# A change to a kernel

A Trainium2 kernel in raw Bass. Each change is traced through the code before it is run; then its result is given, and at the end why.

## The inputs

From the reference program:

~~~python
kernel_name = 'mk_gnn_preln_d2_gnn_r16_8c8140'
~~~

The reference program's inputs, by name, type and shape:

~~~text
x: float32 [6250, 128]
src: int32 [200000]
dst: int32 [200000]
edge_attr_16: float32 [200000, 16]
L0_gnn_Ws: float32 [5, 128, 128]
L0_gnn_Wes: float32 [5, 16, 128]
L0_gnn_a_srcs: float32 [5, 128]
L0_gnn_a_dsts: float32 [5, 128]
L0_gnn_a_edges: float32 [5, 128]
L0_gnn_biases: float32 [5, 128]
L0_gnn_mid_ws: float32 [3, 128, 128]
L1_gnn_theta_w: float32 [128, 128]
L1_gnn_phi_w: float32 [128, 128]
L1_gnn_fc1_w: float32 [128, 128]
L1_gnn_bn0_g: float32 [128]
L1_gnn_bn0_b: float32 [128]
L1_gnn_bn1_g: float32 [128]
L1_gnn_bn1_b: float32 [128]
~~~

## The kernel

This version passes the check below. Parts that the changes do not touch are left out, as marked.

~~~python
import math
from contextlib import ExitStack
import numpy as np
import concourse.bass as bass
from concourse import mybir
ALU = mybir.AluOpType
ACT = mybir.ActivationFunctionType
AX = mybir.AxisListType
F32 = mybir.dt.float32
BF16 = mybir.dt.bfloat16
I32 = mybir.dt.int32
U32 = mybir.dt.uint32
P = 128
G = 4
GE = G * P
RING = 16
TURN = 2 * RING
UN = 8
# ... lines 19 to 31 left out
def at(i):
    return slice(i, i + 1) if isinstance(i, int) else bass.ds(i, 1)
def span(start, size):
    return slice(start, start + size) if isinstance(start, int) else bass.ds(start, size)
def past(i, n):
    return i >= n if isinstance(i, int) else True
def software_pipeline(eng, n, unroll, stages, begin=None):
    low, high = min(o for o, _ in stages), max(o for o, _ in stages)
    first = -(-(unroll - low) // unroll)
    last = (n - high) // unroll
    def step(turn, k):
        if begin is not None:
            begin(turn * unroll + k)
        for offset, stage in stages:
# ... lines 46 to 48 left out
    for j in range(-high, first * unroll):
        step(j // unroll, j % unroll)
    if last > first:
        with eng.Fori(first, last) as turn:
            for k in range(unroll):
                step(turn, k)
    for j in range(max(last, first) * unroll, n - low):
        step(j // unroll, j % unroll)
def staged_pipeline(eng, unroll, stages, begin):
    first = min(low - offset for offset, _, low, _ in stages)
    last = max(high - offset for offset, _, _, high in stages)
    def live_in(turn):
        live = []
        for n, (offset, _, low, high) in enumerate(stages):
            a, b = max(low - offset, turn * unroll), min(high - offset, (turn + 1) * unroll)
# ... lines 64 to 68 left out
    def step(turn, k, live):
        if live is None and not first <= turn * unroll + k < last:
            return
        begin(turn * unroll + k)
        for n, (offset, stage, low, high) in enumerate(stages):
            i = turn * unroll + (k + offset)
            if n in live if live is not None else low <= i < high:
                stage(i, (k + offset) % unroll)
    turn, end = first // unroll, -(-last // unroll)
    while turn < end:
        live, after = live_in(turn), turn + 1
# ... lines 80 to 88 left out
        turn = after
def gnn_kernel(nc, x, src, dst, edge_attr_16, Ws, Wes, a_srcs, a_dsts, a_edges, biases, mid_ws,
# ... lines 91 to 94 left out
    L = Ws.shape[0]
# ... lines 96 to 99 left out
    NQ = -(-E // GE)
    LAST = E - (NQ - 1) * GE
    NG = -(-(NQ + NB - 1) // UN) * UN
    NGP = 4
    NR = NGP * P
    PREP = NG - NB + 1
    DVE_LAG, ACT_LAG, ROWS = 4, 7, 456
    ORDER_DVE, ORDER_ACT = PREP + DVE_LAG + 2, PREP + ACT_LAG + 3
# ... lines 108 to 118 left out
    assert PREP % UN == 0 and ORDER_ACT + NB <= ROWS <= NR
    assert NG + 8 <= NR and NB < 64 and QT <= P and LAST % G == 0 and UN == BATCH
    assert ET % (2 * CH) == 0 and P % ED == 0 and CQ * G * ED == GE and NQ % CQ
    TW = P + 3
    TABLE_PARTS = max(p for p in range(1, 9) if NB % p == 0)
    PB = NB // TABLE_PARTS
    LANE_BITS = 7
    QUAD_BITS = 9
    assert 1 << QUAD_BITS == GE and RING & (RING - 1) == 0
    betas = [math.log(THETA / (i + 1) + 1.0) for i in range(mid_ws.shape[0])]
    src_dram = nc.dram_tensor("sources_by_quad", [NTURN * RING * GE], I32, kind="Internal").ap()
    sorted_dram = nc.dram_tensor("ends_by_block", [E, 2], F32, kind="Internal").ap()
    sorted_attr_dram = nc.dram_tensor("attributes_by_block", [E, ED], F32, kind="Internal").ap()
    row_dram = nc.dram_tensor("group_table", [NR, 6], I32, kind="Internal").ap()
    done_dram = nc.dram_tensor("groups_done", [NR], I32, kind="Internal").ap()
    base_dram = nc.dram_tensor("group_bases", [NR], F32, kind="Internal").ap()
    fresh_dram = nc.dram_tensor("group_opens_quad", [NR], F32, kind="Internal").ap()
# ... lines 136 to 141 stand in the diff
    with ctx:
        def sb(name, shape, dt=F32):
            return ctx.enter_context(nc.sbuf_tensor(name, shape, dt))
        def sem(name):
            return ctx.enter_context(nc.semaphore(name))
# ... lines 147 to 177 left out
        group_base = sb("group_base", [P, NG])
# ... lines 179 to 186 left out
        other_lane = sb("other_lane", [P, UN, G * P], BF16)
        u_edge = sb("u_edge", [P, 2, G])
        work = sb("work", [P, 8, GE])
        hot = sb("hot", [P, 2, GE])
        edge_dst = sb("edge_dst", [P, UN, G])
# ... lines 192 to 194 left out
        rescale = sb("rescale", [P, UN, 1])
# ... lines 196 to 201 left out
        spare = other_lane[:, :, :].rearrange("p r e -> p (r e)").bitcast(F32).rearrange("p (r e) -> p r e", e=GE)
# ... lines 203 to 212 left out
        quad_dst_i = late[0:QT, 6600:6600 + NGP * GE].rearrange("p (t e) -> p t e", t=NGP).bitcast(I32)
        quad_dst_f = late[0:QT, 0:NGP * GE].rearrange("p (t e) -> p t e", t=NGP)
        beside = 2 * ET + 15 * P
        before, ones = acc_flat[:, beside:beside + P], acc_flat[:, beside + P:beside + 2 * P]
# ... lines 217 to 219 left out
        fresh_of = late[:, NB * P + NQ * 6:NB * P + NQ * 6 + NG]
        keep_of = acc_flat[:, 0:NG]
# ... lines 222 to 225 left out
        no_node = rows_flat[0:RING, 6100:6100 + (NTURN * RING * GE - E) // RING].bitcast(I32)
        assert 6600 >= 2 * ET + 14 * P and (NTURN * RING * GE - E) % RING == 0
# ... lines 228 to 274 left out
        lanes_hot = sem("lanes_hot")
# ... lines 276 to 293 left out
        slot_free = sem("slot_free")
        u_made = sem("u_made")
        logits_made = sem("logits_made")
# ... lines 297 to 339 left out
        feat_landed = [sem(f"feat_landed{i}") for i in range(8)]
# ... lines 341 to 356 left out
        def stand_alone(eng, name):
            eng.sem_inc(waited[name], 1)
        IN_RANGE = "the tables' entries are counts of quads and blocks, clamped where they are made"
        def group_row(eng, r):
            _, (quad, slot, block, late_block) = nc.values_load_multi_w_load_instructions(
# ... lines 362 to 365 left out
            return quad, below(slot, RING), below(block, NB), below(late_block, NB)
        arrivals = {}
        def arrival_of(eng, quad, q0):
# ... lines 369 to 372 left out
            eng.reg_alu(named, quad, q0 + 1, ALU.add)
            eng.reg_alu(least, named, 1, ALU.max)
            return least
        def group_words(eng, r, low, high):
            _, words = nc.values_load_multi_w_load_instructions(
                group_rows[0:1, at(r), low:high].rearrange("a g w -> a (g w)"), engines=(eng.engine,),
                min_val=0, max_val=NQ - 1, skip_runtime_bounds_check_because=IN_RANGE)
            return [nc.s_assert_within(w, min_val=0, max_val=n - 1, skip_runtime_bounds_check_because=IN_RANGE)
                    for w, n in zip(words, (NQ, RING, NB, NB, NB, NB)[low:high])]
# ... lines 382 to 561 left out
        def load_chunks(sp):
            def load(i, k, turn):
                if past(i, 2):
                    sp.wait_ge(scattered[k], 32 * CH * turn)
                t = span(i * CH, CH)
                stand_alone(sp, "sp")
# ... lines 568 to 574 left out
        def make_slots(dve):
            c = Chain(dve, slot_chain)
            with dve.Fori(0, NB) as b:
                Chain(dve, slot_count, b).link(
                    nc.vector.tensor_scalar(out=hit_f, in0=hi_f, scalar1=lane_row[0:EP, at(b)], scalar2=None,
                                            op0=ALU.is_equal, op1=ALU.add, accum_out=cnt[:, at(b)]))
                stand_alone(dve, "dve")
            dve.wait_ge(slot_counted, 1)
            c.link(nc.vector.tensor_copy(total, bank[6][:, 64:64 + NB]))
            c.link(nc.vector.tensor_tensor_scan(ends_e, ones_nb, total, 0.0, ALU.mult, ALU.add))
# ... lines 585 to 587 left out
            with dve.Fori(0, NB) as b:
# ... lines 589 to 591 left out
                c.link(nc.vector.tensor_tensor_scan(run_f, hit_i, hit_i, starts_e[0:EP, at(b)], ALU.add, ALU.bypass))
                stand_alone(dve, "dve")
                c.link(nc.vector.copy_predicated(slot_f, hit_i, run_f))
                stand_alone(dve, "dve")
            def place(i, k, turn):
                if past(i, 2):
                    dve.wait_ge(scattered[k], 32 * CH * turn)
                    stand_alone(dve, "dve")
# ... lines 600 to 605 left out
        def scatter_all(pool):
            def scatter(i, k, turn):
                pool.wait_ge(chunk_made, i + 1)
                pool.wait_ge(chunk_landed[k], LANDED * (turn + 1))
                stand_alone(pool, "pool")
# ... lines 611 to 649 left out
        def prepare_rows(block, call, sources, turned, weights, evacuate, table):
# ... lines 651 to 653 left out
            def _(sp):
                to, of = table
                for part_no in range(TABLE_PARTS):
                    blocks = slice(part_no * PB, (part_no + 1) * PB)
                    sp.wait_ge(rows_copied, n0 + (part_no + 1) * PB)
                    stand_alone(sp, "sp")
                    sp.dma_start(to[:, blocks, :], of[:, blocks, :]).then_inc(table_stored, 16)
                sp.wait_ge(table_stored, 16 * TABLE_PARTS * (call + 1))
                stand_alone(sp, "sp")
# ... lines 663 to 666 left out
            def _(pe):
                def turn_rows(i, k, turn):
                    pe.wait_ge(src_made, n0 + i + 1)
                    if past(i, 2):
                        pe.wait_ge(src_copied, n0 + i - 1)
                    nc.tensor.transpose(bank[k][:, 0:P], hp[:, k, :], ident[:, :]).then_inc(src_transposed, 1)
                def project(i, k, turn):
                    pe.wait_ge(src_copied, n0 + i + 1)
                    if past(i, 2):
# ... lines 676 to 680 left out
            def _(act):
                def copy_turned(i, k, turn):
                    act.wait_ge(src_transposed, n0 + i + 1)
                    if past(i, 2):
                        act.wait_ge(rows_made, n0 + i - 1)
                    turned(hp_t[:, k, :], bank[k][:, 0:P]).then_inc(src_copied, 1)
                def copy_rows(i, k, turn):
                    act.wait_ge(rows_made, n0 + i + 1)
                    evacuate(i, bank[4 + k][:, 0:width]).then_inc(rows_copied, 1)
                software_pipeline(act, NB, 2, [(0, copy_turned), (-1, copy_rows)])
        LN_LINKS = 8
        def normalise(block, call, rows_in):
            @block.vector
            def _(dve):
# ... lines 695 to 707 left out
                c.link(nc.vector.scalar_tensor_tensor(out=sq_e, in0=half_gap, scalar=C / 4.0, in1=sq_e,
                                                      op0=ALU.mult, op1=ALU.add))
# ... lines 710 to 721 left out
        def norm_rows(call):
            def sources(dve):
                def make(i, k, turn):
                    if past(i, 2):
# ... lines 726 to 747 left out
        def stream_rows(block, layer):
            q0 = layer * NQ
            @block.sync
            def _(sp):
                def load_idx(i, k, turn):
                    if k % RING == 0 and past(i, TURN):
# ... lines 754 to 760 left out
                def open_slot(i, k, turn):
                    if past(i, RING):
                        groups = sp.value_load(done_of[0:1, at(i - RING)], min_val=1, max_val=NG)
                        sp.wait_ge(slot_free, groups + layer * NG)
                        sp.sem_inc(slots_open, 1)
                software_pipeline(sp, NQ, TURN, [(12, load_idx), (0, relay), (6, open_slot)])
                if 1 <= layer < L:
                    load_first_turns(sp)
                    sp.wait_ge(slot_free, (layer + 1) * NG)
                    sp.sem_inc(slots_open, RING)
                if layer == L - 1:
                    sp.dma_start(fresh_of, fresh_dram.rearrange("(a g) -> a g", a=1)[:, 0:NG].broadcast_to([P, NG]))\
# ... lines 773 to 779 left out
            def _(pool):
# ... lines 781 to 784 left out
                def gather(i, k, turn):
# ... lines 786 to 789 left out
                    stand_alone(pool, "pool")
# ... lines 791 to 795 left out
                software_pipeline(pool, NQ, TURN, [(0, gather)])
        def words_of(slot, word):
            return rows[:, at(slot), :].rearrange("p a (q w) -> p (a q) w", w=TW)[:, :, word]
        def quad_dst(quad):
            return dst_of[:, at(quad), :].rearrange("p a (q b) -> p (a q) b", b=1).broadcast_to([P, G, P])
        def base_of(i):
# ... lines 802 to 807 stand in the diff
        def attend(block, layer):
            g0 = layer * NG
            q0 = layer * NQ
            first, last = layer == 0, layer == L - 1
            state = hx if first else acc
            n0, m0 = (layer + 1) * NB, (layer - 1) * NB
            start0 = 0 if first else 2 + (layer - 1) * START_LINKS
            started = start0 + (2 if first else START_LINKS)
            stream_rows(block, layer)
            def again(i, n):
                return not first or past(i, n)
            def groups(*stages):
                return [(offset, stage, 0, NG) for offset, stage in stages]
            def blocks(*stages):
                return [(offset, stage, PREP, PREP + NB) for offset, stage in stages]
            @block.vector
            def _(dve):
                c = Chain(dve, start_chain, start0)
                if first:
# ... lines 827 to 842 left out
                stand_alone(dve, "dve")
                now = {}
                def fetch(j):
                    if isinstance(j, int) and j + 2 >= ROWS - 4:
                        return
                    words = group_words(dve, j + 2, 0, 4 if first else 5)
                    now["quad"], now["slot"], now["block"], now["late_block"] = words[0:4]
                    now["whole_block"] = words[-1]
                    if last and isinstance(j, int) and j == PREP:
                        dve.wait_ge(x_landed, 64)
                        bias_blocks = bias_last[:, :].rearrange("p (a c) -> p a c", a=1).broadcast_to([P, NB, P])
                        nc.vector.tensor_add(x0[:, :, :], x0[:, :, :], bias_blocks).then_inc(last_bias, 1)
# ... lines 855 to 865 stand in the diff
                        .then_inc(u_made, 1)
                def maximum(i, k):
                    r = k % 2
                    c = Chain(dve, max_chain, (g0 + i) * MAX_LINKS)
                    b = now["block"]
                    dve.wait_ge(low_made, g0 + i + 1)
                    if again(i, 2):
                        dve.wait_ge(att_t_made, g0 + i - 1)
                    nc.vector.scalar_tensor_tensor(out=sloped[:, r, :], in0=bank[r][:, :], scalar=state[:, at(b), P + 2],
                                                   in1=low_side[:, r, :], op0=ALU.add, op1=ALU.max)\
                        .then_inc(sloped_made, 1)
                    dve.wait_ge(sloped_made, g0 + i + 1)
                    if again(i, 1):
                        dve.wait_ge(max_chain, (g0 + i) * MAX_LINKS)
# ... lines 880 to 884 left out
                def keep_top(i, k):
                    dve.wait_ge(shift_made, g0 + i + 1)
                    nc.vector.tensor_scalar(out=neg_top[:, at(now["block"])], in0=neg_now[:, k % 2, :], scalar1=1.0,
                                            scalar2=None, op0=ALU.mult).then_inc(max_chain, 1)
                def accumulate(i, k):
                    b = now["late_block"]
                    dve.wait_ge(slot_free, g0 + i + 1)
                    if again(i, 1):
                        dve.wait_ge(acc_added, g0 + i)
                    of_block = acc[:, at(b), 0:P + 1].rearrange("p a c -> p (a c)")
                    ins = nc.vector.scalar_tensor_tensor(out=of_block, in0=of_block,
                                                         scalar=rescale[:, k, :], in1=bank[4 + k % 2][:, 0:P + 1],
                                                         op0=ALU.mult, op1=ALU.add)
                    if first:
# ... lines 899 to 901 left out
                def invert_weight(i, k):
                    dve.wait_ge(acc_added, g0 + i)
                    stand_alone(dve, "dve")
                    nc.vector.reciprocal(share[:, k % 2, :], acc[:, at(now["whole_block"]), 0]).then_inc(share_made, 1)
                def conv_and_start(i, k):
# ... lines 907 to 909 left out
                    stand_alone(dve, "dve")
                    nc.vector.scalar_tensor_tensor(out=hp4[:, k % 4, :], in0=rows_of(acc, b), scalar=share[:, k % 2, :],
                                                   in1=block_of(x0, b), op0=ALU.mult, op1=ALU.add)\
# ... lines 913 to 920 left out
                def add_conv(i, k):
                    b = now["whole_block"]
                    dve.wait_ge(share_made, m0 + i - PREP + 1)
                    stand_alone(dve, "dve")
                    nc.vector.scalar_tensor_tensor(out=block_of(x0, b), in0=rows_of(acc, b), scalar=share[:, k % 2, :],
                                                   in1=block_of(x0, b), op0=ALU.mult, op1=ALU.add)\
                        .then_inc(norm_chain, 1)
                def moments(i, k):
                    dve.wait_ge(norm_chain, (i - PREP) * NORM_LINKS + 1)
                    stand_alone(dve, "dve")
                    nc.vector.bn_stats(block_of(ln_stat, now["whole_block"]), block_of(x0, now["whole_block"]))\
                        .then_inc(norm_chain, 1)
                def center(i, k):
                    b = now["whole_block"]
                    dve.wait_ge(norm_chain, (i - PREP) * NORM_LINKS + 2)
                    stand_alone(dve, "dve")
                    nc.vector.tensor_scalar(out=ln_mv[:, at(b), 0], in0=ln_stat[:, at(b), 1], scalar1=ln_stat[:, at(b), 4],
                                            scalar2=-0.5, op0=ALU.add, op1=ALU.mult).then_inc(norm_chain, 1)
                if first:
                    stages = groups((0, maximum), (-4, accumulate), (0, keep_top), (2, edge_side))
                elif last:
                    stages = blocks((-DVE_LAG, invert_weight)) + groups((0, maximum)) + blocks((-DVE_LAG, add_conv)) \
                        + groups((-4, accumulate)) + blocks((-DVE_LAG, moments)) + groups((0, keep_top)) \
                        + blocks((-DVE_LAG, center)) + groups((2, edge_side))
                else:
                    stages = blocks((-DVE_LAG, invert_weight)) + groups((0, maximum)) \
                        + blocks((-DVE_LAG, conv_and_start)) + groups((-4, accumulate), (0, keep_top), (2, edge_side)) \
                        + blocks((-6, bend))
                staged_pipeline(dve, UN, stages, fetch)
                if last:
# ... lines 951 to 957 left out
                    c.link(nc.vector.scalar_tensor_tensor(out=sq_e, in0=half_gap, scalar=C / 4.0, in1=sq_e,
                                                          op0=ALU.mult, op1=ALU.add))
# ... lines 960 to 965 left out
                        nc.vector.tensor_mul(acc[:, blocks_of, 1:P + 1], acc[:, blocks_of, 1:P + 1],
                                             ln_mv[:, blocks_of, 1:2].broadcast_to([P, PB, P])).then_inc(v_scaled, 1)
                    nc.vector.tensor_mul(ln_mv[:, :, 0], ln_mv[:, :, 0], ln_mv[:, :, 1]).then_inc(means_scaled, 1)
            @block.tensor
            def _(pe):
# ... lines 971 to 976 stand in the diff
                        nc.tensor.matmul(bank[r][:, q * P:(q + 1) * P], u_edge[:, r, q:q + 1].broadcast_to([P, P]),
                                         ident[:, :], start=True, stop=False, is_transpose=True)
                        ins = nc.tensor.matmul(bank[r][:, q * P:(q + 1) * P], other_lane[:, k, q * P:(q + 1) * P],
                                               mask_ident[:, :], start=False, stop=True)
                    ins.then_inc(logits_made, 1)
                def turn_att(i, k):
                    r = k % 2
                    pe.wait_ge(att_t_made, g0 + i + 1)
                    if again(i, 2):
                        pe.wait_ge(att_made, g0 + i - 1)
# ... lines 987 to 990 left out
                def weigh(i, k):
                    r = k % 2
                    if first:
                        quad, slot, _, _ = group_row(pe, i)
                        pe.wait_ge(lanes_hot, i + 1)
                    else:
                        slot = group_word(pe, i, 1, RING)
                    pe.wait_ge(att_made, g0 + i + 1)
                    if again(i, 2):
                        pe.wait_ge(acc_added, g0 + i - 1)
                    if first:
                        for q in range(G):
                            nc.tensor.matmul(bank[4 + r][:, 2 * P:2 * P + HW], hot[:, r, q * P:(q + 1) * P],
                                             terms[:, at(quad), q, :].rearrange("p a w -> p (a w)"),
# ... lines 1005 to 1011 left out
                def turn_rows(i, k):
# ... lines 1013 to 1016 left out
                    elif layer > 1 or past(i, PREP + 1):
# ... lines 1018 to 1036 left out
                if first:
                    stages = groups((-3, weigh), (2, logits), (-1, turn_att))
                elif last:
                    stages = blocks((-7, project)) + groups((-3, weigh), (2, logits)) + blocks((-5, turn_rows)) \
                        + groups((-1, turn_att))
                else:
                    stages = blocks((-7, project)) + groups((-3, weigh)) + blocks((-6, mix_rows)) + groups((2, logits)) \
                        + blocks((-5, turn_rows)) + groups((-1, turn_att))
                staged_pipeline(pe, UN, stages, lambda j: None)
            @block.scalar
            def _(act):
                now = {}
                def fetch(j):
                    if isinstance(j, int) and j + 3 >= ROWS:
                        return
                    words = group_words(act, j + 3, 2, 3 if first else 6)
# ... lines 1053 to 1055 left out
                def low(i, k):
                    r = k % 2
                    act.wait_ge(start_chain, started)
                    act.wait_ge(logits_made, g0 + i + 1)
                    if again(i, 2):
                        act.wait_ge(sloped_made, g0 + i - 1)
                    nc.scalar.activation(low_side[:, r, :], bank[r][:, :], ACT.Identity, bias=v_low[:, at(now["block"])],
                                         scale=ATT_SLOPE).then_inc(low_made, 1)
                def exps(i, k):
                    r = k % 2
                    act.wait_ge(shift_made, g0 + i + 1)
                    if again(i, 2):
                        act.wait_ge(att_turned, g0 + i - 1)
# ... lines 1069 to 1071 left out
                def copy_att(i, k):
                    r = k % 2
                    act.wait_ge(att_turned, g0 + i + 1)
                    if again(i, 2):
                        act.wait_ge(slot_free, g0 + i - 1)
                    nc.scalar.activation(att[:, r, :], bank[2 + r][:, :], ACT.Copy).then_inc(att_made, 1)
                def hot_lanes(i, k):
                    act.wait_ge(u_made, g0 + i + 1)
                    if past(i, 2):
# ... lines 1081 to 1086 stand in the diff
                    turned = bank[6][:, 0:P]
                    if last:
                        act.wait_ge(rows_made, n0 + j - 1)
                        ins = nc.scalar.activation(hp_t2[:, r, :], turned, ACT.Copy)
                    else:
                        if layer > 1 or past(i, PREP + 2):
# ... lines 1093 to 1096 left out
                def copy_mixed(i, k):
                    j = i - PREP
                    act.wait_ge(mixed, m0 + j + 1)
                    if layer > 1 or past(i, PREP + 2):
                        act.wait_ge(mix_bent, m0 + j - 1)
                    nc.scalar.activation(mx2[:, k % 2, :], bank[6][:, P:2 * P], ACT.Copy).then_inc(mix_copied, 1)
                def copy_rows(i, k):
                    j, b = i - PREP, now["stored_block"]
                    act.wait_ge(rows_made, n0 + j + 1)
                    stand_alone(act, "act")
# ... lines 1107 to 1113 left out
                def relu_rows(i, k):
# ... lines 1115 to 1117 left out
                    stand_alone(act, "act")
                    nc.scalar.activation(hp4[:, k % 4, :], block_of(x0, b), ACT.Relu, bias=ln_mv[:, at(b), 0])\
                        .then_inc(src_made, 1)
                def store_rows(i, k):
                    b = now["stored_block"]
                    act.wait_ge(rows_copied, n0 + i - PREP + 1)
                    stand_alone(act, "act")
                    act.dma_start(tab_blocks[(layer + 1) % 2][:, at(b), 1:TW].rearrange("p a c -> p (a c)"),
                                  acc[:, at(b), 1:TW].rearrange("p a c -> p (a c)")).then_inc(rows_stored, 16)
                if last:
                    act.dma_start(x0[:, 0:NB - 1, :], x[0:(NB - 1) * P, :].rearrange("(b p) c -> p b c", p=P))\
# ... lines 1129 to 1143 stand in the diff
                        .then_inc(ln_act, 1)
        base_f, fresh_f, done_f = (counts_f[:, i, :] for i in range(3))
        crossed = ln_stat[:, :, :].rearrange("p b s -> p (b s)")[:, 0:NGP * NB].rearrange("p (j b) -> p j b", j=NGP)
        def by_group(t):
            return t.rearrange("p (a b) -> p a b", a=1).broadcast_to([P, NGP, NB])
        def by_block(t):
            return t.rearrange("p (j a) -> p j a", a=1).broadcast_to([P, NGP, NB])
        def attr_chunk(of, i):
            n = min(CQ, NQ - 1 - i * CQ)
            return n, of[i * CQ * GE:(i * CQ + n) * GE, :].rearrange("(c p q) d -> p c q d", p=P, q=G)
        def load_attributes(sp, chunks, of):
            for i in chunks:
# ... lines 1156 to 1161 left out
                if n < CQ:
                    sp.dma_start(to[0:LAST // G, n, :, :], of[(NQ - 1) * GE:E, :].rearrange("(p q) d -> p q d", q=G))\
# ... lines 1164 to 1172 left out
        with nc.Block() as block:
# ... lines 1174 to 1191 left out
            def _(sp):
# ... lines 1193 to 1205 left out
                sp.dma_start(group_base[:, :], base_dram.rearrange("(a g) -> a g", a=1)[:, 0:NG].broadcast_to([P, NG]))\
# ... lines 1207 to 1223 left out
            def _(pe):
# ... lines 1225 to 1236 left out
                def turn_attributes(i, k, turn):
# ... lines 1238 to 1240 left out
                    if past(i, 2):
                        pe.wait_ge(attr_copied, i - 1)
                    for j in range(GE // P):
# ... lines 1244 to 1246 left out
                def make_terms(i, k, turn):
                    r = k % 2
                    pe.wait_ge(attr_copied, i + 1)
                    if past(i, 2):
                        pe.wait_ge(terms_copied, i - 1)
                    for j in range(GE // P):
# ... lines 1253 to 1256 left out
                def chunks(low, high):
                    turns = low // 8
                    software_pipeline(pe, high - low, 8, [
                        (0, lambda i, k, turn: turn_attributes(i + low, k, turn + turns)),
                        (-1, lambda i, k, turn: make_terms(i + low, k, turn + turns))])
# ... lines 1262 to 1266 left out
            def _(act):
# ... lines 1268 to 1273 left out
                def copy_turned(i, k, turn):
                    act.wait_ge(attr_turned, i + 1)
                    if past(i, 2):
# ... lines 1277 to 1286 left out
            def _(dve):
# ... lines 1288 to 1296 left out
                c.link(nc.vector.tensor_scalar(out=starts_e[:, 1:SIGNS], in0=starts_e[:, 1:SIGNS], scalar1=float(E),
                                               scalar2=0.5, op0=ALU.add, op1=ALU.mult))
# ... lines 1299 to 1303 left out
                c.link(nc.vector.tensor_scalar_add(parts, ends_e, float(GE - 1)))
# ... lines 1305 to 1308 left out
                c.link(nc.vector.tensor_tensor_scan(ends, ones_nb, begun, 0.0, ALU.mult, ALU.add))
# ... lines 1310 to 1329 left out
                c.link(nc.vector.tensor_tensor(out=fresh_f, in0=quads, in1=quads_before, op=ALU.not_equal))
# ... lines 1331 to 1343 left out
                c.link(nc.vector.tensor_tensor_scan(seen, ones_nb, occupied, 0.0, ALU.mult, ALU.add))
                c.link(nc.vector.tensor_sub(gap, block_no, seen))
                c.link(nc.vector.tensor_scalar(out=late_rank, in0=seen, scalar1=seen[:, NB - 1:NB],
                                               scalar2=float(NB - 1), op0=ALU.subtract, op1=ALU.add))
# ... lines 1348 to 1387 left out
        def scale_sums(block, layer):
            @block.gpsimd
            def _(pool):
                def scale(i, k, turn):
                    if past(i, 2):
                        pool.wait_ge(own_made, layer * NB + i - 1)
                        stand_alone(pool, "pool")
# ... lines 1395 to 1397 left out
        def conv_rows(layer, finish, used):
            def sources(dve):
                def add_own(i, k, turn):
                    dve.wait_ge(part_made, layer * NB + i + 1)
                    stand_alone(dve, "dve")
                    nc.vector.scalar_tensor_tensor(out=own[:, k, :], in0=rows_of(hx, i), scalar=from_self[:, at(i)],
                                                   in1=part[:, k, :], op0=ALU.mult, op1=ALU.add)\
                        .then_inc(own_made, 1)
                def make(i, k, turn):
                    dve.wait_ge(own_made, layer * NB + i + 1)
                    if used is src_made and past(i, 2):
                        dve.wait_ge(src_transposed, (layer + 1) * NB + i - 1)
                    stand_alone(dve, "dve")
# ... lines 1411 to 1436 left out
        g0, q0 = L * NG, L * NQ
        with nc.Block() as block:
# ... lines 1439 to 1442 left out
            def _(act):
# ... lines 1444 to 1449 left out
                def fetch(j):
                    now["quad"], now["slot"], now["block"], _ = group_row(act, j + 2)
                def place_rows(i, k, turn):
                    act.wait_ge(quads_ready, arrival_of(act, now["quad"], q0))
                    if past(i, 4):
                        act.wait_ge(feat_summed, i - 3)
                    stand_alone(act, "act")
                    nc.scalar.activation(edge_dst[:, k, :], dst_of[:, at(now["quad"]), :].rearrange("p a q -> p (a q)"),
# ... lines 1458 to 1461 left out
                def place_u(i, k, turn):
                    if past(i, 2):
                        act.wait_ge(feat_summed, i - 1)
                        stand_alone(act, "act")
                    nc.scalar.activation(u_cur[:, k % 2, :], block_of(ub, now["block"]), ACT.Identity,
                                         scale=ln_mv[:, at(now["block"]), 1]).then_inc(u_placed, 1)
                def store(i, k, turn):
                    quad = group_word(act, i, 0, NQ)
                    act.wait_ge(feat_made, i + 1)
                    if past(i, 1):
                        act.wait_ge(feat_stored, 16 * i)
                    stand_alone(act, "act")
                    act.dma_start(e0_dram[:, span(quad * GE, GE)], feat[:, k % 4, :]).then_inc(feat_stored, 16)
                software_pipeline(act, NG, UN, [(2, place_rows), (0, place_u), (-2, store)], fetch)
                act.wait_ge(feat_stored, 16 * NG)
            @block.tensor
            def _(pe):
                def spread_lanes(i, k, turn):
                    r = k % 2
                    pe.wait_ge(slot_free, g0 + i + 1)
                    if past(i, 2):
# ... lines 1483 to 1488 left out
                def features(i, k, turn):
# ... lines 1490 to 1492 left out
                    if past(i, 2):
# ... lines 1494 to 1500 left out
                software_pipeline(pe, NG, UN, [(1, spread_lanes), (0, features)])
            @block.vector
            def _(dve):
# ... lines 1504 to 1506 left out
                c.link(nc.vector.tensor_scalar(out=keep_of, in0=fresh_of, scalar1=-1.0, scalar2=1.0,
                                               op0=ALU.mult, op1=ALU.add))
                c.link(nc.vector.memset(feat[:, 3, :], 0.0))
                now = {}
                def fetch(j):
                    if not isinstance(j, int) or j >= 1:
                        now["quad"] = group_word(dve, j - 1, 0, NQ)
                def one_hot(i, k, turn):
                    r = k % 2
                    dve.wait_ge(lanes_spread, i + 1)
                    if past(i, 2):
                        dve.wait_ge(feat_summed, i - 1)
                    nc.vector.tensor_scalar(out=hot_t[:, r, :], in0=bank[r][:, :], scalar1=base_of(i),
                                            scalar2=lane_col[:, :], op0=ALU.subtract, op1=ALU.is_equal)\
                        .then_inc(hot_made, 1)
                def add_to_quad(i, k, turn):
                    dve.wait_ge(feat_summed, i + 1)
                    if past(i, 1):
                        dve.wait_ge(feat_made, i)
                    if past(i, 4):
                        dve.wait_ge(feat_stored, 16 * (i - 3))
                        dve.wait_ge(feat_counted, i - 3)
                    nc.vector.scalar_tensor_tensor(out=feat[:, k % 4, :], in0=feat[:, (k - 1) % 4, :],
                                                   scalar=keep_of[:, at(i)], in1=bank[2 + k % 2][:, :],
                                                   op0=ALU.mult, op1=ALU.add).then_inc(feat_made, 1)
                def count(i, k, turn):
                    dve.wait_ge(feat_made, i + 1)
                    if past(i, 1):
                        dve.wait_ge(feat_counted, i)
                    stand_alone(dve, "dve")
                    nc.vector.bn_stats(bn_st[:, at(now["quad"]), :].rearrange("p a c -> p (a c)"), feat[:, k % 4, :])\
                        .then_inc(feat_counted, 1)
                software_pipeline(dve, NG, UN, [(1, one_hot), (0, add_to_quad), (-1, count)], fetch)
        FILL = NQ * GE / E
# ... lines 1541 to 1569 left out
        feat_in = rows_flat[:, 0:8 * GE].rearrange("p (k e) -> p k e", e=GE)
        relued = work[:, 0:4, :]
        with nc.Block() as block:
            @block.sync
            def _(sp):
                def load(i, k, turn):
                    if past(i, 8):
                        sp.wait_ge(relu_made, i - 7)
                    sp.dma_start(feat_in[:, k, :], e0_dram[:, span(i * GE, GE)]).then_inc(feat_landed[k], 16)
                software_pipeline(sp, NQ, BATCH, [(0, load)])
# ... lines 1580 to 1586 stand in the diff
                        .then_inc(relu_made, 1)
                software_pipeline(act, NQ, BATCH, [(0, relu)])
            @block.tensor
            def _(pe):
                def multiply(i, k, turn):
                    pe.wait_ge(relu_made, i + 1)
                    if past(i, 4):
# ... lines 1594 to 1608 left out
        EMPTY = (NQ * GE - E) / E
        shift_row = work[:, 2:4, :]
        with nc.Block() as block:
            @block.vector
            def _(dve):
                c = Chain(dve, bn_chain1)
                whole_moments(c, FILL)
                c.link(nc.vector.scalar_tensor_tensor(out=mean, in0=pad_y, scalar=-EMPTY, in1=mean,
                                                      op0=ALU.mult, op1=ALU.add))
                c.link(nc.vector.tensor_mul(tmp, pad_y, pad_y))
                c.link(nc.vector.scalar_tensor_tensor(out=var, in0=tmp, scalar=-EMPTY, in1=var,
                                                      op0=ALU.mult, op1=ALU.add))
# ... lines 1621 to 1638 left out
        def hots(unit, eng, name, tiles, made):
            def stage(i, k, turn):
                eng.wait_ge(c_lane, i + 1)
                if past(i, 2):
                    eng.wait_ge(c_summed, i - 1)
                stand_alone(eng, name)
# ... lines 1645 to 1649 left out
        with nc.Block() as block:
            @block.gpsimd
            def _(pool):
                software_pipeline(pool, NG, BATCH, [(0, hots(nc.gpsimd, pool, "pool", range(2, G), c_hot_late))])
            @block.sync
            def _(sp):
                def load(i, k, turn):
                    quad = group_word(sp, i, 0, NQ)
                    if past(i, 8):
                        sp.wait_ge(c_relu, i - 7)
                    sp.dma_start(feat_in[:, k, :], e0_dram[:, span(quad * GE, GE)]).then_inc(feat_landed[k], 16)
                software_pipeline(sp, NG, BATCH, [(0, load)])
# ... lines 1662 to 1668 stand in the diff
                        .then_inc(c_relu, 1)
                def relu_message(i, k, turn):
                    act.wait_ge(c_biased, i + 1)
                    if past(i, 2):
                        act.wait_ge(c_summed, i - 1)
                    nc.scalar.activation(message[:, k % 2, :], biased[:, k % 2, :], ACT.Relu).then_inc(c_msg, 1)
                software_pipeline(act, NG, BATCH, [(2, relu), (-1, relu_message)])
            @block.tensor
            def _(pe):
                def multiply(i, k, turn):
                    pe.wait_ge(c_relu, i + 1)
                    if past(i, 2):
# ... lines 1681 to 1686 left out
                def add_up(i, k, turn):
# ... lines 1688 to 1690 left out
                    if past(i, 2):
# ... lines 1692 to 1697 left out
                software_pipeline(pe, NG, BATCH, [(1, multiply), (-2, add_up)])
            @block.vector
            def _(dve):
                def add_shift(i, k, turn):
                    dve.wait_ge(c_fc, i + 1)
                    if past(i, 2):
# ... lines 1704 to 1707 left out
                def fetch(j):
                    now["quad"], _, _, now["late_block"] = group_row(dve, j + 3)
                def edge_lanes(i, k, turn):
                    nc.vector.tensor_scalar(out=edge_dst[:, k, :], in0=dst_of[:, at(now["quad"]), :].rearrange("p a q -> p (a q)"),
                                            scalar1=base_of(i), scalar2=None, op0=ALU.subtract).then_inc(c_lane, 1)
                def add_group(i, k, turn):
                    b = now["late_block"]
                    dve.wait_ge(c_summed, i + 1)
                    if past(i, 1):
# ... lines 1717 to 1719 left out
                software_pipeline(dve, NG, BATCH, [(0, add_shift), (-1, hots(nc.vector, dve, "dve", range(0, 2), c_hot)),
                                             (-3, add_group), (3, edge_lanes)], fetch)
        with nc.Block() as block:
            @block.vector
            def _(dve):
                def part_of(n):
                    blocks = slice(n * PB, (n + 1) * PB)
                    return acc[:, blocks, 1:P + 1], hx[:, blocks, 1:P + 1], x0[:, blocks, :], ub[:, blocks, :]
# ... lines 1728 to 1735 left out
                def finish(n):
                    messages, _, x1, result = part_of(n)
                    dve.wait_ge(sums_finished, n + 1)
                    nc.vector.scalar_tensor_tensor(out=result, in0=messages, scalar=0.0, in1=x1,
                                                   op0=ALU.max, op1=ALU.add).then_inc(out_made, 1)
# ... lines 1741 to 1759 left out
def kernel(**inputs):
# ... lines 1761 to 1764 left out
    for name in _INS:
        a = np.ascontiguousarray(inputs[name])
        arrays[f"in_{name}"] = a
        args.append(nc.dram_tensor(f"in_{name}", a.shape, mybir.dt.from_np(a.dtype), kind="ExternalInput").ap())
    shape = tuple(inputs['x'].shape)
    out = nc.dram_tensor("out", shape, F32, kind="ExternalOutput").ap()
# ... lines 1771 to 1773 left out
~~~

## The check

Each version is built for the chip and then run in the instruction-level simulator with its race detector on. The run must end, and the outputs must be finite and agree with the reference within bounds. A version can fail by a data race, a semaphore race, a deadlock, NaN or inf, wrong values, a read of memory that it has not written, or a refusal by the build. The simulator fills memory that was never written with NaN and refuses most reads of bytes that still belong to an earlier tile.

## Change 1, to the kernel above

~~~diff
--- before.py
+++ after.py
@@ -136,6 +136,7 @@
     order_dram = nc.dram_tensor("blocks_by_last_group", [NR], I32, kind="Internal").ap()
     tables = [nc.dram_tensor(f"node_table{i}", [NB * P, TW], F32, kind="Internal").ap() for i in range(2)]
     e0_dram = nc.dram_tensor("edge_features", [P, NQ * GE], F32, kind="Internal").ap()
+    masks_dram = nc.dram_tensor("other_lanes_by_group", [NG, P, GE], BF16, kind="Internal").ap()
     idx_turns = src_dram.rearrange("(t s p q) -> t p s q", s=RING, p=P, q=G)
     tab_blocks = [t.rearrange("(b p) c -> p b c", p=P) for t in tables]
     ctx = ExitStack()
@@ -802,6 +803,9 @@
             return group_base[:, at(i)]
         lanes_kept_row = bank[7][:, 0:P]
         lanes_by_tile = lanes_kept_row.rearrange("p (a c) -> p a c", a=1).broadcast_to([P, G, P])
+        MASKS = 2 * NG
+        def mask_of(i):
+            return masks_dram[at(i), :, :].rearrange("a p e -> p (a e)")
         MAX_LINKS = 3
         START_LINKS = 6
         NORM_LINKS = 3
@@ -855,11 +859,13 @@
                         dve.wait_ge(last_bias, 1)
                 def edge_side(i, k):
                     quad, slot = now["quad"], now["slot"]
-                    if first and past(i, UN):
-                        dve.wait_ge(lanes_hot, i - (UN - 1))
-                    nc.vector.scalar_tensor_tensor(out=other_lane[:, k, :].rearrange("p (q c) -> p q c", c=P),
-                                                   in0=lanes_by_tile, scalar=base_of(i), in1=quad_dst(quad),
-                                                   op0=ALU.add, op1=ALU.not_equal)
+                    if first:
+                        if past(i, UN):
+                            dve.wait_ge(lanes_hot, i - (UN - 1))
+                            dve.wait_ge(feat_landed[k], i * 2 - k * 2)
+                        nc.vector.scalar_tensor_tensor(out=other_lane[:, k, :].rearrange("p (q c) -> p q c", c=P),
+                                                       in0=lanes_by_tile, scalar=base_of(i), in1=quad_dst(quad),
+                                                       op0=ALU.add, op1=ALU.not_equal)
                     dve.wait_ge(quads_ready, arrival_of(dve, quad, q0))
                     nc.vector.tensor_add(u_edge[:, k % 2, :], words_of(slot, P + 1),
                                          terms[:, at(quad), :, layer].rearrange("p a q -> p (a q)"))\
@@ -971,6 +977,8 @@
                 def logits(i, k):
                     r = k % 2
                     pe.wait_ge(u_made, g0 + i + 1)
+                    if not first:
+                        pe.wait_ge(feat_landed[k], i * 2 + (layer * MASKS + 16 - k * 2))
                     if again(i, 2):
                         pe.wait_ge(sloped_made, g0 + i - 1)
                     for q in range(G):
@@ -1081,6 +1089,18 @@
                         act.wait_ge(slot_free, g0 + i - 1)
                     nc.scalar.activation(hot[:, k % 2, :], other_lane[:, k, :], ACT.Identity,
                                          bias=one_col[:, :], scale=-1.0).then_inc(lanes_hot, 1)
+                def store_mask(i, k):
+                    act.wait_ge(u_made, g0 + i + 1)
+                    stand_alone(act, "act")
+                    act.dma_start(mask_of(i), other_lane[:, k, :]).then_inc(feat_landed[k], 16)
+                def load_mask(i, k):
+                    act.wait_ge(logits_made, g0 + i + 1)
+                    stand_alone(act, "act")
+                    act.dma_start(other_lane[:, k, :], mask_of(i + UN)).then_inc(feat_landed[k], 16)
+                def load_next_mask(i, k):
+                    act.wait_ge(logits_made, g0 + i + 1)
+                    stand_alone(act, "act")
+                    act.dma_start(other_lane[:, k, :], mask_of(i + UN - NG)).then_inc(feat_landed[k], 16)
                 def copy_turned(i, k):
                     j, r = i - PREP, k % 2
                     act.wait_ge(src_transposed, n0 + j + 1)
@@ -1129,15 +1149,22 @@
                         .then_inc(x_landed, 16)
                     act.dma_start(x0[0:TAIL, NB - 1, :], x[(NB - 1) * P:N, :]).then_inc(x_landed, 16)
                 if first:
-                    stages = groups((1, low), (0, exps), (-2, copy_att), (-2, hot_lanes))
+                    stages = groups((1, low), (0, exps), (-2, copy_att), (-2, hot_lanes), (-2, store_mask))
                 elif last:
-                    stages = blocks((-ACT_LAG, copy_rows), (-5, relu_rows)) + groups((1, low), (0, exps)) \
+                    stages = blocks((-ACT_LAG, copy_rows), (-5, relu_rows)) + groups((1, low)) \
+                        + [(1, load_mask, 0, NG - UN)] + groups((0, exps)) \
                         + blocks((-5, copy_turned)) + groups((-2, copy_att))
                 else:
-                    stages = blocks((-ACT_LAG, copy_rows)) + groups((1, low)) + blocks((-6, copy_mixed)) \
+                    stages = blocks((-ACT_LAG, copy_rows)) + groups((1, low)) \
+                        + [(1, load_mask, 0, NG - UN), (1, load_next_mask, NG - UN, NG)] + blocks((-6, copy_mixed)) \
                         + groups((0, exps)) + blocks((-5, copy_turned)) + groups((-2, copy_att)) \
                         + blocks((-ACT_LAG, store_rows))
                 staged_pipeline(act, UN, stages, fetch)
+                if first:
+                    act.wait_ge(logits_made, NG)
+                    for k in range(UN):
+                        act.wait_ge(feat_landed[k], MASKS)
+                        act.dma_start(other_lane[:, k, :], mask_of(k)).then_inc(feat_landed[k], 16)
                 if last:
                     act.wait_ge(norm_chain, NB * NORM_LINKS + 4)
                     nc.scalar.activation(ln_stat[:, :, 3], ln_stat[:, :, 2], ACT.Sqrt, bias=eps_col[:, :], scale=1.0 / C)\
@@ -1580,7 +1607,7 @@
             @block.scalar
             def _(act):
                 def relu(i, k, turn):
-                    act.wait_ge(feat_landed[k], 16 * (turn + 1))
+                    act.wait_ge(feat_landed[k], L * MASKS + 16 * (turn + 1))
                     if past(i, 4):
                         act.wait_ge(fc_made, i - 3)
                     nc.scalar.activation(relued[:, k % 4, :], feat_in[:, k, :], ACT.Relu, bias=shift_c, scale=scale)\
@@ -1662,7 +1689,7 @@
             @block.scalar
             def _(act):
                 def relu(i, k, turn):
-                    act.wait_ge(feat_landed[k], 16 * (len(range(k, NQ, 8)) + turn + 1))
+                    act.wait_ge(feat_landed[k], L * MASKS + 16 * (len(range(k, NQ, 8)) + turn + 1))
                     if past(i, 2):
                         act.wait_ge(c_fc, i - 1)
                     nc.scalar.activation(relued3[:, k % 2, :], feat_in[:, k, :], ACT.Relu, bias=shift_c, scale=scale)\
~~~

### Trace

1. The hunks in order.
 - `masks_dram`: new Internal DRAM tensor [NG, 128, 512] bf16.
 - `MASKS = 2 * NG` and `mask_of(i)`: a [128, 512] view of one group.
 - `edge_side`: the write of `other_lane[:, k]` happens only in layer 0, with a new wait on `feat_landed[k]`.
 - `logits`: PE waits on `feat_landed[k]` in later layers.
 - `store_mask`, `load_mask`, `load_next_mask`: DMAs on ACT's queue between `other_lane` and `masks_dram`, +16 on `feat_landed[k]`.
 - ACT stage lists, and an eight-DMA preload at the end of layer 0.
 - The two `relu` waits get a base of `L * MASKS`.

2. Shapes and legality. `other_lane` is [P, UN, G*P] bf16, so slot k is [128, 512]. `masks_dram[at(i), :, :]` rearranged "a p e -> p (a e)" with a = 1 is [128, 512] bf16. There is no cast, so a DMA on ACT's queue is allowed; the Trainium skill's DMA page ties only cast and accumulate to GpSimd. The slowest dim is 128 on both sides, far below 65,535 descriptors per engine. A register-indexed DRAM operand on ACT already occurs in `store_rows`. SBUF does not grow.

3. Layer 0 stores. NG is a multiple of UN = 8, so i = 8t + k. `edge_side(i)` for i >= 8 waits `feat_landed[k] >= i * 2 - k * 2` = 16t. For i = 8, k = 0 that is 16, which is store 0. For i = 19, k = 3 it is 32, stores 3 and 11. For i = NG - 1, k = 7 it is 2*NG - 16, all earlier stores of that slot. In a register-indexed turn the formula is the same, and a value of 0 would pass at once. Can two stores of one slot be in flight and mix counts? `store_mask(i)` waits `u_made >= i + 1`, which follows `edge_side(i)`, which waited for store i-8. One at a time, so the count is exact. `hot_lanes(i)` on ACT reads the same slot, but the next writer also waits `lanes_hot`.

4. Is the slot written before the store reads it? The mask write itself carries no increment; the following `tensor_add` on DVE does. `logits` in the passing code reads `other_lane` after the same `u_made`. DVE's queue is strict FIFO by the skill, and the mask instruction precedes the incrementing one, so the store has the producer ordering that PE's read has.

5. Deadlock in layer 0. `edge_side(i)` is at DVE step i-2 and needs `store_mask(i-8)`, at ACT step i-6. That step needs `low(i-5)`, `exps(i-6)`, `copy_att(i-8)`, all fed by DVE steps up to i-6 and PE steps near them. The older wait on `lanes_hot >= i - 7` already required `hot_lanes(i-8)`, listed directly before the store. The only added element is the DMA's latency; no cycle.

6. The preload. ACT waits `logits_made >= NG`, then per k `feat_landed[k] >= MASKS`. Stores per slot are NG/8, each 16, giving 2*NG = MASKS: exact. The DRAM bytes of `mask_of(k)` were written by a store counted on that same semaphore, so the read follows landed data. PE's reads are closed by `logits_made`. The value becomes MASKS + 16.

7. Who else reads `other_lane` at that moment? `hot_lanes` on ACT itself. The preload does not wait on `lanes_hot`. PE's `weigh(i)` waits `lanes_hot >= i + 1`, and `copy_att(NG-1)` waits `slot_free >= NG - 2`; taking that as the completion of weighing group NG-3, the reads up to group NG-3 are seen. Groups NG-2 and NG-1, slots 6 and 7, are not covered by a printed semaphore wait. What stands between is queue order: `hot_lanes(i)` is listed before `store_mask(i)` on ACT, that store must land fully, and only then is the preload of the slot issued. The skill says the sequencer waits for earlier instructions to be dispatched only, not completed. So the order rests on the ACTIVATE finishing before a DMA round trip of about 2 us that was issued after it. A [128, 512] ACTIVATE lasts about 0.6 to 0.7 us on the skill's formula, but its start can trail its dispatch. This is a weak spot of two slots; whether the race detector counts it is not settled by the printed lines.

8. Later layers, waits of PE. `logits(i)` waits `i * 2 + layer * MASKS + 16 - k * 2` = layer*MASKS + 16(t+1). Layer 1, i = 0: MASKS + 16, met by the preload. i = 8: MASKS + 32, met by `load_mask(0)`, which loads group 8 into slot 0. i = NG - 1: MASKS + 2*NG, met by `load_mask(NG-9)`, which loads NG-1 into slot 7. Each load waits `logits_made >= g0 + i + 1`, so PE has finished with the slot and the previous load has landed. Counts do not mix.

9. Layer turnover. In a middle layer `load_next_mask` runs for i = NG-8 .. NG-1 and loads groups 0 .. 7 into slots 0 .. 7. Each slot gains NG/8 DMAs, so it ends at 2*MASKS + 16 after layer 1, which is what layer 2 asks at i = k. The last layer has only `load_mask`, giving MASKS - 16, so the end is L*MASKS. Both `relu` bases equal that, and `past(i, 8)` in their loaders is unchanged. With L = 2 the preload goes straight to the last layer and the sum is the same.

10. Can the new ranges break `staged_pipeline`? It takes low and high per stage and guards single steps with `low <= i < high`. The boundary NG-8 with offset 1 falls inside a turn; part of `live_in` is left out, so how that turn is classified cannot be read. `blocks` already uses ranges whose offsets cut turns.

11. Deadlock in later layers. `logits(i)` at PE step i-2 needs `load_mask(i-8)` at ACT step i-9, after `low(i-8)`, which waits `logits_made` of i-8. Seven steps of slack; no circle.

12. What did the removed DVE write protect? In later layers `edge_side` still writes `u_edge[k % 2]` after `maximum(i-2)`, whose `low_made` follows `logits(i-2)`. That order stays. Nothing else in the printed attention code writes `other_lane`. `spare` aliases it in F32; its users are left out, so a use of `spare` between layers cannot be checked.

13. Weighing. Every semaphore value agrees over the first, middle and last trips, DRAM is written before it is read, and PE's reads are closed by `logits_made`. The riskiest access is the preload into slots 6 and 7 against ACT's own `hot_lanes`; it is separated by ACT's queue order followed by `act.wait_ge(feat_landed[k], MASKS)`, which holds unless the detector demands the ACTIVATE's own completion. A data race there is the main alternative; a pass is somewhat more likely.

Verdict before the run: it passes the check (chance of passing: 60 in 100).

### Result

The version failed with a data race.

~~~text
RaceCondition: Single-core race (core 0)
WRITE(other_lane) without proper synchronization with prior op READ(other_lane) which is Activation instruction #2876, but this WRITE is only synchronized with Activation instructions through #2873. The current op is SDMA packets on HWDGE queue of Activation (qActDynamicHW) engines 0,1,2,3,4,5,6,7,8,9,10,11,12,13,14,15 (#448 on engine 0).
Prior Instruction I-9949 : ACT Activation wait:S[slot_free]>=437 out=[dt.float32@hot_set:[[1024, 128], [1, 512]]] in=[dt.bfloat16@other_lane_set+3072:[[4096, 128], [1, 512]], dt.float32@one_col_set:[[1, 128], [1, 1]], -1, 0] func=ActivationFunctionType.Identity  update:S[lanes_hot]++1
Current Instruction I-9979 : ACT DMACopy wait:S[feat_landed6]>=880 out=[dt.bfloat16@other_lane_set+3072:[[4096, 128], [1, 512]]] in=[dt.bfloat16@other_lanes_by_group_set+393216:[[512, 128], [1, 512]]] queue=qActDynamicHW mode=Copy oob_is_err=True cce_op=AluOpType.bypass single_packet=False ant_dge_precooked=True  update:S[feat_landed6]+=16
~~~

## Trying a fix

Step 7 found it: #2876, waiting `slot_free` >= 437, is `hot_lanes(438)`, reading slot 6 (3072 / 512); the preload, waiting `feat_landed6` >= 880, knows Activation only through #2873. Slot 7 has the same gap. ACT must see all NG `lanes_hot` increments before the eight DMAs.

~~~diff
--- before.py
+++ after.py
@@ -1163,4 +1163,5 @@
                 if first:
                     act.wait_ge(logits_made, NG)
+                    act.wait_ge(lanes_hot, NG)
                     for k in range(UN):
                         act.wait_ge(feat_landed[k], MASKS)
~~~

Each `hot_lanes` adds one to `lanes_hot` on completion, so NG is reached only after the reads of slots 6 and 7 have ended. The increments precede the wait on ACT, and its remaining inputs do not depend on the preload, so no circle arises. In later layers the printed reader of the slots is PE, closed by `logits_made`. What remains is a hidden fault in layers the run had not reached, such as a left-out use of `spare`. Chance of passing: 82 in 100.

The patched version passed the check.

The run confirms that the missing order was the wait on `lanes_hot`; the patched version was not run on a chip. The patch cures the fault and keeps the whole change. The one wait before the loop also holds the preloads of slots 0 to 5 behind the last two reads, where a wait only for slots 6 and 7 would have done.

## Why change 1 failed

An overwrite must be ordered after the completion of every read of the slot, reads by the issuing engine included. The rule comes from the message; the Trainium skill's PSUM page supports it, since the sequencer waits for earlier engine instructions to be dispatched, not completed. Before the change DVE wrote the slots, in layer 0 behind its own `lanes_hot` wait. On a chip the order is equally unenforced, though the preceding store's DMA time probably leaves the read finished; actual corruption is unclear and not run.

The trace in hindsight. Step 7 found the exact pair and both slots. It then left open whether the detector would count a gap that "rests on the ACTIVATE finishing before a DMA round trip of about 2 us", and step 13 called the access "separated by ACT's queue order". Duration is not ordering. The store waits `u_made`, not `lanes_hot`, so its landing says nothing about the ACTIVATE beside it. The message shows that the store's landing does not stand in for the ACTIVATE's read: the preload waits `feat_landed6` >= 880, and is still only synchronized with Activation instructions through #2873.

Step 3's "One at a time" and the counts of steps 6, 8 and 9 hold. Step 12 stopped at the left-out users of `spare`; the patched version passed with them as they were.

To carry over. When a DMA is added that overwrites a buffer, list each earlier compute reader and find a wait, direct or through a chain of other waits, or an explicit drain, that puts the DMA after that reader's completion, including compute instructions of the engine whose queue issues the DMA; a sibling DMA's landing covers them only if that DMA was itself ordered after their completion.
